# A change to a kernel

A Trainium2 kernel in raw Bass. Each change is traced through the code before it is run; then its result is given, and at the end why.

## The inputs

From the reference program:

~~~python
kernel_name = 'mk_flamingo_gated_d1_seqx_r8_75d11d'
~~~

The reference program's inputs, by name, type and shape:

~~~text
x: float32 [4, 512, 128]
ctx_1024: float32 [4, 77, 128]
mask_BxS2_bk0: bool [4, 77]
g_xattn: float32 [1]
g_ffn: float32 [1]
L0_xattn_W_Q: float32 [128, 128]
L0_xattn_b_Q: float32 [128]
L0_xattn_W_K: float32 [128, 128]
L0_xattn_b_K: float32 [128]
L0_xattn_W_V: float32 [128, 128]
L0_xattn_b_V: float32 [128]
L0_xattn_W_O: float32 [128, 128]
L0_xattn_b_O: float32 [128]
L0_ffn_Wr: float32 [128, 8]
L0_ffn_Wg: float32 [8, 128, 64]
L0_ffn_Wu: float32 [8, 128, 64]
L0_ffn_Wd: float32 [8, 64, 128]
L0_ffn_Sg: float32 [128, 128]
L0_ffn_Su: float32 [128, 128]
L0_ffn_Sd: float32 [128, 128]
L0_ffn_expert_bias: float32 [8]
~~~

## The kernel

This version passes the check below. Parts that the changes do not touch are left out, as marked.

~~~python
from contextlib import ExitStack
import concourse.bass as bass
from concourse import mybir
F32 = mybir.dt.float32
F32R = mybir.dt.float32r
U8 = mybir.dt.uint8
ALU = mybir.AluOpType
ACT = mybir.ActivationFunctionType
AX = mybir.AxisListType
P = 128
B = 4
S = 512
D = 128
NT = S // P
H = 16
DH = D // H
LK = 77
G = 4
HG = H // G
GR = HG * DH
TERMS = 3
KR = TERMS * GR
MR = 2 * HG
GK = HG * LK
HALF = 2 * GK
NC = 5
CH = 2 * NC
GS = 436
E = 8
FE = 64
EC = E * FE // P
FC = EC + 1
EPS = 1e-5
QB = 3
PR = 4
HR = 4
LAG = 2
CHUNKS = CH * B
FFN = FC * B
MAX_RUN = [2, 2, 2, 2, 2, 1, 1]
MAXJ = [(0, 6), (6, 12), (12, 16)]
def chunk_rows(c):
    return min(P, HALF - P * c)
def kx_parts(half, c):
    parts = []
    if P * c < GK:
        parts.append((2 * half, 2 * half * GS + P * c))
    if P * c + chunk_rows(c) > GK:
        parts.append((2 * half + 1, 2 * half * GS + P + P * c))
    return parts
STEP = {
    "ln1_stats": [None, None, 0, 6], "ln1_apply": [None, None, 1, 8],
    "t1": [None, None, 2, 12], "xnt": [None, None, 1, 12], "q": [None, None, 3, 14],
    "qh": [None, None, 2, 12], "ql": [None, None, 4, 14],
    "k": [None, None, 4, 14], "kx": [None, None, 4, 14], "v": [None, 3, 5, 14], "vr": [1, 5, 8, 16],
    "mx": [None, 0, 9, 20], "split_max": [None, 6, 16, 26], "mt": [None, 7, 17, 27],
    "inverse0": [9, 16, 25, 37], "normalise0": [10, 18, 27, 39], "inverse1": [12, 22, 31, None], "normalise1": [14, 24, 33, None],
    "last_normalise": [41, 42],
# ... lines 59 to 62 left out
}
def due(stage, step):
    return [b for b, at in enumerate(STEP[stage]) if at == step]
def max_due(step):
    return [(b, n) for b in range(B) if STEP["mx"][b] is not None and 0 <= step - STEP["mx"][b] < len(MAX_RUN)
            for n in range(sum(MAX_RUN[:step - STEP["mx"][b]]), sum(MAX_RUN[:step - STEP["mx"][b] + 1]))]
def repeats_due(step):
    return [(b, i) for b in range(B) for i in range(3) if STEP["vr"][b] is not None and STEP["vr"][b] + i == step]
def drain_order():
    order = [("k", 0), ("k", 1), ("v", 0)] + [("mx", 0, n) for n in range(3 * NT)] + [("mt", 0)]
    for step in range(CHUNKS + FFN):
        if step >= CHUNKS:
            order.append(("up", step - CHUNKS))
        order += [("mx", b, n) for b, n in max_due(step)]
        for stage in ("mt", "k", "v"):
            order += [(stage, b) for b in due(stage, step)]
        order += [("vr", b, i) for b, i in repeats_due(step)]
        order += [("rt", b) for b in due("rt", step)]
    return order
DRAIN = {use: n for n, use in enumerate(drain_order())}
def ffn_chunk(n):
    b, k = n // FC, n % FC
    return b, (k - 1) % FC if b < B - 1 else k
def build(nc, x, ctx, mask, mask_t, g_att, g_ffn, w_q, b_q, b_qx, w_k, b_k, w_v, b_v, w_o, b_o,
          w_r, w_g, w_u, w_d, s_g, s_u, s_d, e_bias, out):
    with ExitStack() as stack:
        def sb(name, shape, dt=F32):
            return stack.enter_context(nc.sbuf_tensor(name, shape, dt))
        def ps(name):
            return stack.enter_context(nc.psum_tensor(name, [P, 512], F32))
        def sem(name):
            return stack.enter_context(nc.semaphore(name))
        X = sb("X", [P, B, NT, D])
        XR = sb("XR", [P, B, NT, D])
        CTX = sb("CTX", [LK, B, D])
        MASK8 = sb("MASK8", [LK, B, LK], U8); MASKT = sb("MASKT", [LK, B], U8)
        WQ = sb("WQ", [D, D]); WK = sb("WK", [D, D]); WV = sb("WV", [D, D]); WO = sb("WO", [D, D])
        BQ = sb("BQ", [D, 1]); BV = sb("BV", [D, 1]); BO = sb("BO", [P, D])
        BK = sb("BK", [KR, G]); BQX = sb("BQX", [KR, G])
        GATES = sb("GATES", [P, 2]); TG = sb("TG", [P, 2])
        WR = sb("WR", [D, E]); EB = sb("EB", [P, E])
        WGU = sb("WGU", [D, 2, FC * P])
        WD = sb("WD", [P, FC, D])
        ID = sb("ID", [P, P])
        NEG_HALF = sb("NEG_HALF", [P, NT]); EULER = sb("EULER", [P, NT])
        RANK = sb("RANK", [P, E])
        WKX = sb("WKX", [D, G, TERMS, GR])
        WOG = sb("WOG", [D, D])
        BVB = sb("BVB", [D, P])
        BIAS = sb("BIAS", [P, D])
        SEL = sb("SEL", [LK, 3, LK], F32R)
        BD = sb("BD", [P, NC, H // 2, DH])
        MK = sb("MK", [KR, HG])
        MI = sb("MI", [P, HG])
        MIH = sb("MIH", [2 * H, H])
        SELE0 = sb("SELE0", [2 * E, E])
        SELE = sb("SELE", [2 * E, E, FE], F32R)
        WGUH = sb("WGUH", [D, 2, FC * P], F32R); WGUL = sb("WGUL", [D, 2, FC * P], F32R)
        WRX = sb("WRX", [D, 2, E], F32R)
        WDG = sb("WDG", [P, FC, D])
        INV = sb("INV", [LK, B, LK]); RV = sb("RV", [LK, B])
        NV = sb("NV", [LK, B]); NV1 = sb("NV1", [LK, B]); RNV = sb("RNV", [LK, B])
        VC = sb("VC", [LK, B]); ALLM = sb("ALLM", [LK, B]); VE = sb("VE", [LK, B])
        AI = sb("AI", [LK, B, 2, LK])
        CT = sb("CT", [D, B, 2, LK])
        ST1 = sb("ST1", [P, B, NT, 6]); MV1 = sb("MV1", [P, B, NT, 2])
        VE1 = sb("VE1", [P, B, NT]); RS1 = sb("RS1", [P, B, NT])
        XN = sb("XN", [P, 2, NT, D]); XNT = sb("XNT", [D, 2, S])
        QH = sb("QH", [D, 2, S], F32R); QL = sb("QL", [D, 2, S], F32R)
        QX = sb("QX", [KR + MR, QB, G, S], F32R)
        KF = sb("KF", [KR, 2, G, LK]); KS = sb("KS", [KR, 2, G, LK], F32R)
        KX = sb("KX", [KR + MR, QB, G * GS], F32R)
        VF = sb("VF", [LK, 2, 2, D // 2])
        VRH = sb("VRH", [LK, 2, 4, D // 2], F32R); VRL = sb("VRL", [LK, 2, 2, D // 2], F32R)
        VBD = sb("VBD", [P, QB, NC, 2, P])
        MX = sb("MX", [P, B, NT, H])
        MHL = sb("MHL", [P, B, NT, G, 2, HG], F32R)
        MT = sb("MT", [2 * H, 2, S], F32R)
        PROB = sb("PROB", [P, PR, S])
        LD = sb("LD", [P, S]); RD = sb("RD", [P, S])
        AT = sb("AT", [D, S])
# ... lines 144 to 147 left out
        WQX = PROB[:, 0, 0:TERMS * D].rearrange("p (g j r) -> p g j r", g=G, j=TERMS)
        IND = X2L[0:2 * H].rearrange("p b s -> p (b s)")[:, S:S + H * LK]
        LG = sb("LG", [P, B, NT, E]); LG2 = sb("LG2", [P, B, NT, E])
        EQ = sb("EQ", [P, B, 2, NT, E]); CA = sb("CA", [P, B, 2, NT, E]); OH = sb("OH", [P, B, 2, NT, E])
        M12 = sb("M12", [P, B, 2, NT]); RK = sb("RK", [P, B, 2, NT])
        DM = sb("DM", [P, B, NT]); EX = sb("EX", [P, B, NT]); SM = sb("SM", [P, B, NT])
        W1 = sb("W1", [P, B, NT]); W2 = sb("W2", [P, B, NT])
        RA = sb("RA", [P, B, NT, E]); RB = sb("RB", [P, B, NT, E]); RW = sb("RW", [P, B, NT, E])
        RHL = sb("RHL", [P, B, NT, 2, E], F32R)
        RWT = sb("RWT", [2 * E, B, S], F32R)
        AR = sb("AR", [P, 2, S])
        SL, HID, OUT = XNT, PROB, XN
# ... lines 160 to 163 left out
        post = ps("post")
# ... lines 165 to 173 left out
        const_ready = sem("const_ready")
        xb_ready = sem("xb_ready"); rs1_ready = sem("rs1_ready"); rs2_ready = sem("rs2_ready")
        ex_ready = sem("ex_ready"); wffn_ready = sem("wffn_ready")
        dve = sem("dve")
        prep = sem("prep")
        var1_ready = sem("var1_ready"); xn_ready = sem("xn_ready"); ql_ready = sem("ql_ready")
        ct_ready = sem("ct_ready"); ks_ready = sem("ks_ready"); vr_ready = sem("vr_ready")
        mhl_ready = sem("mhl_ready")
        bias_ready = sem("bias_ready")
        drained = sem("drained")
# ... lines 184 to 193 left out
        filled = sem("filled")
# ... lines 195 to 200 left out
        CONST_ID, CONST_PAD, CONST_BD, CONST_RANK = 1, 2, 4, 5
        Q0_BANK = [sring[0], sring[1], acc[0], acc[1]]
        block = stack.enter_context(nc.Block())
        def tok(ap, b):
            return ap.rearrange("b (p t) d -> b p t d", t=NT)[b]
        def col(ap):
            return ap.rearrange("(p o) -> p o", o=1)
        def on_all(ap, n):
            return ap.rearrange("(o k) -> o k", o=1).to_broadcast([n, ap.shape[0]])
# ... lines 210 to 220 left out
            def send_q(b):
                if b >= QB:
                    sp.wait_ge(s_done, CH * (b - QB + 1))
                sp.wait_ge(qh_ready, b)
                for term, src in enumerate((QH, QH, QL)):
                    if src is QL:
                        sp.wait_ge(ql_ready, b)
                    for g in range(G):
                        rows = slice(GR * g, GR * g + GR)
                        sp.dma_start(QX[GR * term:GR * term + GR, b % QB, g, :].bitcast(F32),
                                     src[rows, b % 2, :].bitcast(F32)).then_inc(d_q[b], 16)
            def send_max(b):
                if b >= QB:
                    sp.wait_ge(s_done, CH * (b - QB + 1))
                sp.wait_ge(drained, DRAIN[("mt", b)] + 1)
                for g in range(G):
                    sp.dma_start(QX[KR:KR + MR, b % QB, g, :].bitcast(F32),
                                 MT[MR * g:MR * g + MR, b % 2, :].bitcast(F32)).then_inc(d_m[b], 16)
# ... lines 239 to 261 left out
        def _(pool):
            steps = [0]
            def step(ins):
                steps[0] += 1
                ins.then_inc(pool_step, 1)
                pool.wait_ge(pool_step, steps[0])
# ... lines 268 to 274 left out
            def rstd(mv, ve, rs, b, ready):
                step(pool.tensor_scalar(ve[:, b], mv[:, b, :, 1], EPS, None, ALU.add))
                pool.tensor_tensor(rs[:, b], ve[:, b], NEG_HALF[:], ALU.pow).then_inc(ready, 1)
# ... lines 278 to 286 left out
            pool.affine_select(out=BD[:], in_=BD[:], compare_op=ALU.is_ge, fill=0.0, base=LK - 1,
                               pattern=[[-P, NC], [LK, H // 2], [0, DH]], channel_multiplier=-1).then_inc(const_ready, 2)
            pool.dma_start(GATES[:, 0:1], on_all(g_att, P)).then_inc(d_gate, 16)
            pool.dma_start(GATES[:, 1:2], on_all(g_ffn, P)).then_inc(d_gate, 16)
# ... lines 291 to 294 left out
            for e in range(E):
                last = pool.memset(RANK[:, e:e + 1], float(E - e))
                if e < E - 1:
                    step(last)
            last.then_inc(const_ready, 1)
            def residual_bias(b):
                pool.wait_ge(d_x[b], 16)
                pool.wait_ge(bias_ready, 1)
                pool.tensor_tensor(XR[:, b], X[:, b], BIAS[:].unsqueeze(1).to_broadcast([P, NT, D]), ALU.add).then_inc(xb_ready, 1)
            pool.wait_ge(d_ffn, 16 * 7)
            pool.tensor_copy(WGUH[:], WGU[:]).then_inc(wffn_ready, 1)
            pool.tensor_copy(WRX[:, 0], WR[:]).then_inc(wffn_ready, 1)
            pool.wait_ge(wffn_ready, 2)
            pool.tensor_tensor(WRX[:, 1], WR[:], WRX[:, 0].bitcast(F32), ALU.subtract).then_inc(wffn_ready, 1)
            pool.tensor_tensor(WGUL[:], WGU[:], WGUH[:].bitcast(F32), ALU.subtract).then_inc(wffn_ready, 1)
            pool.wait_ge(tanh_ready, 1)
            pool.tensor_scalar(WDG[:], WD[:], TG[:, 1:2], None, ALU.mult).then_inc(wffn_ready, 1)
            pool.wait_ge(var1_ready, 3)
            rstd(MV1, VE1, RS1, 2, rs1_ready)
            pool.wait_ge(var1_ready, 4)
            rstd(MV1, VE1, RS1, 3, rs1_ready)
            residual_bias(0)
            for now in range(CHUNKS + FFN):
                for b in due("project", now):
                    if b + 1 < B:
                        residual_bias(b + 1)
                for b in due("residual", now):
                    pool.wait_ge(var2_ready, b + 1)
                    rstd(MV2, VE2, RS2, b, rs2_ready)
                for b in due("pick", now):
# ... lines 325 to 327 left out
        def _(act):
# ... lines 329 to 333 left out
            def repeated(wx, w):
                return act.activation(wx, w[:].rearrange("p (g r) -> p g r", g=G).unsqueeze(2).to_broadcast([D, G, TERMS, GR]), ACT.Copy)
            act.wait_ge(d_wq, 16)
            repeated(WQX, WQ).then_inc(wqx_ready, 1)
            act.wait_ge(d_wk, 16)
            repeated(WKX[:], WK).then_inc(wqx_ready, 1)
            def xnt(b):
                act.wait_ge(t1_done, b + 1)
                if b == 2:
                    act.wait_ge(q0_done, G)
                if b == 3:
                    act.wait_ge(q_done, 1)
                act.activation(XNT[:, b % 2], pre[:], ACT.Copy).then_inc(xnt_ready, 1)
            def qh(b):
                act.wait_ge(q_done, b)
                if b >= 3:
                    act.wait_ge(d_q[b - 2], 16 * TERMS * G)
                act.activation(QH[:, b % 2], pre[:], ACT.Identity, bias=BQ[:]).then_inc(qh_ready, 1)
            def first_context(pair):
                act.wait_ge(ct_done, pair + 1)
                act.activation(CT[:, 2 * pair:2 * pair + 2].rearrange("p b a k -> p (b a k)"), post[:, 0:4 * LK], ACT.Copy).then_inc(ct_ready, 1)
            def first_queries(g):
                act.wait_ge(q0_done, g + 1)
                act.activation(QX[0:KR, 0, g], Q0_BANK[g][0:KR, :], ACT.Identity, bias=BQX[:, g:g + 1]).then_inc(q0h_ready, 1)
            def indicator(s):
                act.activation(KX[KR:KR + MR, s].rearrange("p (g c) -> p g c", g=G)[:, :, 0:GK]
                               .rearrange("p g (h k) -> p g h k", h=HG),
                               MI[KR:KR + MR, :].unsqueeze(1).unsqueeze(3).to_broadcast([MR, G, HG, LK]),
                               ACT.Copy).then_inc(ind_ready, 1)
            def kx(b, heads=range(HG)):
                act.wait_ge(ks_ready, b + 1)
                if b >= QB:
                    act.wait_ge(s_done, CH * (b - QB + 1))
                for h in heads:
                    act.activation(KX[0:KR, b % QB].rearrange("p (g c) -> p g c", g=G)[:, :, LK * h:LK * h + LK],
                                   KS[:, b % 2].bitcast(F32), ACT.Copy, scale=MK[:, h:h + 1]).then_inc(kx_ready, 1)
            def exp(n):
                rows = chunk_rows(n % NC)
                act.wait_ge(s_done, n + 1)
                if n >= PR:
                    act.wait_ge(pv_done, n - PR + 1)
                act.activation(PROB[0:rows, n % PR], sring[n % 2][0:rows, :], ACT.Exp, scale=DH ** -0.5).then_inc(exp_ready, 1)
            def inverse(b, half):
                n = 2 * b + half
                num, den = (slice(0, 64), slice(64, P)) if half == 0 else (slice(64, P), slice(0, 64))
                act.wait_ge(pv_done, NC * (n + 1))
                act.activation(LD[num], acc[n % 2][den, :], ACT.Ln).then_inc(ln_ready, 1)
                act.wait_ge(ln_ready, n + 1)
                if n >= 2:
                    act.wait_ge(at_ready, n - 1)
                act.activation(RD[num], LD[num], ACT.Exp, scale=-1.0).then_inc(rd_ready, 1)
            def x2h(b):
                act.wait_ge(t2_done, b + 1)
                act.activation(X2H[:, b], post[:], ACT.Copy).then_inc(x2h_ready, 1)
# ... lines 388 to 408 left out
            def silu(n):
                act.wait_ge(gate_done, n + 1)
                if n >= 2:
                    act.wait_ge(drained, DRAIN[("up", n - 2)] + 1)
                act.activation(SL[:, n % 2], sring[n % 2][:], ACT.Silu).then_inc(silu_ready, 1)
# ... lines 414 to 431 left out
        def _(v):
            steps = [0]
            def step(ins):
                steps[0] += 1
                ins.then_inc(dve, 1)
                v.wait_ge(dve, steps[0])
            def mark(ins):
                steps[0] += 1
                ins.then_inc(dve, 1)
                return steps[0]
            def stats(src, st, mv, b, ready):
                for t in range(NT):
                    m = mark(v.bn_stats(st[:, b, t], src[:, b, t]))
                v.wait_ge(dve, m)
                for t in range(NT):
                    last = v.bn_aggr(mv[:, b, t], st[:, b, t])
                    if t < NT - 1:
                        mark(last)
                last.then_inc(ready, 1)
            def ln1_stats(b):
                v.wait_ge(d_x[b], 16)
                stats(X, ST1, MV1, b, var1_ready)
            def ln1_apply(b):
                v.wait_ge(rs1_ready, b + 1)
                if b >= 2:
                    v.wait_ge(t1_done, b - 1)
                for t in range(NT):
                    v.tensor_scalar(XN[:, b % 2, t], X[:, b, t], MV1[:, b, t, 0:1], RS1[:, b, t:t + 1],
                                    ALU.subtract, ALU.mult).then_inc(xn_ready, 1)
            def ql(b):
                v.wait_ge(q_done, b)
                v.wait_ge(qh_ready, b)
                if b >= 3:
                    v.wait_ge(d_q[b - 2], 16 * TERMS * G)
                v.scalar_tensor_tensor(QL[:, b % 2], pre[:], BQ[:], QH[:, b % 2].bitcast(F32), ALU.add, ALU.subtract).then_inc(ql_ready, 1)
            def first_queries(g):
                lo = slice(2 * GR, KR)
                v.wait_ge(q0h_ready, g + 1)
                v.scalar_tensor_tensor(QX[lo, 0, g], Q0_BANK[g][lo, :], BQX[lo, g:g + 1], QX[lo, 0, g].bitcast(F32),
                                       ALU.add, ALU.subtract).then_inc(q0l_ready, 1)
            def full(use):
                v.wait_ge(filled, DRAIN[use] + 1)
                return dring[DRAIN[use] % 2]
            def keys_k(b):
                bank = full(("k", b))
                v.tensor_tensor(KF[:, b % 2], bank[0:KR, 0:GK].rearrange("p (g k) -> p g k", g=G),
                                BK[:].unsqueeze(2).to_broadcast([KR, G, LK]), ALU.add).then_inc(drained, 1)
                v.wait_ge(drained, DRAIN[("k", b)] + 1)
                if b >= 2:
                    v.wait_ge(kx_ready, HG * (b - 1))
                step(v.tensor_copy(KS[:, b % 2], KF[:, b % 2]))
                lo = slice(GR, 2 * GR)
                v.tensor_tensor(KS[lo, b % 2], KF[lo, b % 2], KS[lo, b % 2].bitcast(F32), ALU.subtract).then_inc(ks_ready, 1)
            def keys_v(b):
                bank = full(("v", b))
                v.tensor_scalar(VF[:, b % 2], bank[0:LK, 0:D].rearrange("p (a c) -> p a c", a=2), VE[:, b:b + 1], None, ALU.mult).then_inc(drained, 1)
                v.wait_ge(drained, DRAIN[("v", b)] + 1)
                if b >= 2:
                    v.wait_ge(filled, DRAIN[("vr", b - 2, 2)] + 1)
                mark(v.tensor_copy(VRH[:, b % 2, 0:4:3], VF[:, b % 2]))
                step(v.tensor_copy(VRH[:, b % 2, 1:3], VE[:, b:b + 1].unsqueeze(2).to_broadcast([LK, 2, D // 2])))
                v.tensor_tensor(VRL[:, b % 2], VF[:, b % 2], VRH[:, b % 2, 0:4:3].bitcast(F32), ALU.subtract).then_inc(vr_ready, 1)
            def keys_vr(b, i):
                bank = full(("vr", b, i))
                first, last = 2 * i, min(2 * i + 2, NC)
                if i == 0 and b >= QB:
                    v.wait_ge(pv_done, CH * (b - QB + 1))
                v.tensor_tensor(VBD[:, b % QB, first:last].rearrange("p c a (t n) -> p c (a t) n", t=2),
                                bank[:, 0:(last - first) * 2 * P].rearrange("p (c q n) -> p c q n", q=4, n=P // 2),
                                BD[:, first:last].rearrange("p c h d -> p c (h d)").unsqueeze(2).to_broadcast([P, last - first, 4, P // 2]),
                                ALU.mult).then_inc(drained, 1)
            def maximum(b, n):
                bank = full(("mx", b, n))
                h0, h1 = MAXJ[n % 3]
                v.tensor_reduce(MX[:, b, n // 3, h0:h1], bank[:, 0:(h1 - h0) * LK].rearrange("p (h k) -> p h k", k=LK), AX.X, ALU.max).then_inc(drained, 1)
            def split_max(b):
                v.wait_ge(drained, DRAIN[("mx", b, 3 * NT - 1)] + 1)
                mx = MX[:, b].rearrange("p t (g r) -> p (t g) r", g=G)
                hl = MHL[:, b].rearrange("p t g m r -> p (t g) m r")
                step(v.tensor_scalar(hl[:, :, 0, :], mx, -1.0, None, ALU.mult))
                v.scalar_tensor_tensor(hl[:, :, 1, :], mx, -1.0, hl[:, :, 0, :].bitcast(F32), ALU.mult, ALU.subtract).then_inc(mhl_ready, 1)
            def max_rows(b):
                bank = full(("mt", b))
                if b == 2:
                    v.wait_ge(s_done, CH)
                if b == 3:
                    v.wait_ge(d_m[1], 16 * G)
                v.tensor_copy(MT[:, b % 2], bank[0:2 * H, :]).then_inc(drained, 1)
            def normalise(b, half):
                n = 2 * b + half
                num = slice(0, 64) if half == 0 else slice(64, P)
                v.wait_ge(rd_ready, n + 1)
                if b >= 1:
                    v.wait_ge(o_done, b)
                v.tensor_tensor(AT[num], acc[n % 2][num, :], RD[num], ALU.mult).then_inc(at_ready, 1)
            def last_normalise(part):
                n = 2 * B - 1
                num, den, toks = slice(64, P), slice(0, 64), slice(S // 2 * part, S // 2 * (part + 1))
                v.wait_ge(pv_done, NC * (n + 1))
                v.wait_ge(at_ready, n - 1)
                step(v.reciprocal(RD[num, toks], acc[n % 2][den, toks]))
                v.wait_ge(o_done, B - 1)
                last = v.tensor_tensor(AT[num, toks], acc[n % 2][num, toks], RD[num, toks], ALU.mult)
                if part == 0:
                    mark(last)
                else:
                    last.then_inc(at_ready, 1)
            def residual(b):
                v.wait_ge(o_done, b + 1)
                v.wait_ge(xb_ready, b + 1)
                v.tensor_tensor(XR[:, b].rearrange("p t d -> p (t d)"), post[:], XR[:, b].rearrange("p t d -> p (t d)"), ALU.add).then_inc(x1_ready, 1)
                v.wait_ge(x1_ready, b + 1)
                stats(XR, ST2, MV2, b, var2_ready)
            def ln2_apply(b):
                v.wait_ge(rs2_ready, b + 1)
                if b >= 1:
                    v.wait_ge(t2_done, b)
                for t in range(NT):
                    v.tensor_scalar(XN2[:, t], XR[:, b, t], MV2[:, b, t, 0:1], RS2[:, b, t:t + 1],
                                    ALU.subtract, ALU.mult).then_inc(xn2_ready, 1)
            def x2l(b):
                v.wait_ge(x2h_ready, b + 1)
                v.tensor_tensor(X2L[:, b], post[:], X2H[:, b].bitcast(F32), ALU.subtract).then_inc(x2l_ready, 1)
            def over_experts(a):
                return a.unsqueeze(2).to_broadcast([P, NT, E])
            def over_tiles(a):
                return a.unsqueeze(1).to_broadcast([P, NT, E])
            def pick(b, k, logits):
                step(v.tensor_reduce(M12[:, b, k], logits, AX.X, ALU.max))
                step(v.tensor_tensor(EQ[:, b, k], logits, over_experts(M12[:, b, k]), ALU.is_equal))
                step(v.tensor_tensor(CA[:, b, k], EQ[:, b, k], over_tiles(RANK[:]), ALU.mult))
                step(v.tensor_reduce(RK[:, b, k], CA[:, b, k], AX.X, ALU.max))
                step(v.tensor_tensor(OH[:, b, k], over_tiles(RANK[:]), over_experts(RK[:, b, k]), ALU.is_equal))
            def logit_sum(b):
                v.wait_ge(lg_done, b + 1)
                v.tensor_reduce(LG2[:, b], post[:, 0:NT * 2 * E].rearrange("p (t m e) -> p t e m", t=NT, m=2), AX.X, ALU.add).then_inc(lg_ready, 1)
            def first_pick(b):
                v.wait_ge(lg_ready, b + 1)
                v.wait_ge(const_ready, CONST_RANK)
                step(v.tensor_tensor(LG[:, b], LG2[:, b], over_tiles(EB[:]), ALU.add))
                pick(b, 0, LG[:, b])
                step(v.scalar_tensor_tensor(LG2[:, b], OH[:, b, 0], -3.0e38, LG[:, b], ALU.mult, ALU.add))
            def second_pick(b):
                pick(b, 1, LG2[:, b])
                v.tensor_tensor(DM[:, b], M12[:, b, 1], M12[:, b, 0], ALU.subtract).then_inc(dm_ready, 1)
            def route_weights(b):
                v.wait_ge(ex_ready, b + 1)
                step(v.tensor_scalar(SM[:, b], EX[:, b], 1.0, None, ALU.add))
                step(v.reciprocal(W1[:, b], SM[:, b]))
                step(v.tensor_tensor(W2[:, b], EX[:, b], W1[:, b], ALU.mult))
                mark(v.tensor_tensor(RA[:, b], OH[:, b, 0], over_experts(W1[:, b]), ALU.mult))
                step(v.tensor_tensor(RB[:, b], OH[:, b, 1], over_experts(W2[:, b]), ALU.mult))
                step(v.tensor_tensor(RW[:, b], RA[:, b], RB[:, b], ALU.add))
                step(v.tensor_copy(RHL[:, b, :, 0], RW[:, b]))
                v.tensor_tensor(RHL[:, b, :, 1], RW[:, b], RHL[:, b, :, 0].bitcast(F32), ALU.subtract).then_inc(rhl_ready, 1)
            def finish_rows(b):
                v.wait_ge(y_done, b + 1)
                if b >= 2:
                    v.wait_ge(d_out[b - 2], 16)
                bank = y_bank[b % 2]
                v.tensor_tensor(OUT[:, b % 2].rearrange("p t d -> p (t d)"), bank[:], XR[:, b].rearrange("p t d -> p (t d)"), ALU.add).then_inc(out_ready, 1)
            v.wait_ge(const_ready, CONST_ID)
            v.tensor_reduce(MK[:], ID[0:KR, 0:KR].rearrange("p (j h d) -> p h j d", j=TERMS, h=HG), AX.XY, ALU.add).then_inc(prep, 1)
            v.tensor_reduce(MI[KR:KR + MR], ID[KR:KR + MR, KR:KR + MR].rearrange("p (j h) -> p h j", h=HG), AX.X, ALU.add).then_inc(prep, 1)
            v.tensor_reduce(MIH[:].rearrange("p (g h) -> p g h", g=G), ID[0:2 * H, 0:2 * H].rearrange("p (g j h) -> p g h j", g=G, j=2), AX.X, ALU.add).then_inc(prep, 1)
            v.tensor_reduce(SELE0[:], ID[0:2 * E, 0:2 * E].rearrange("p (j e) -> p e j", j=2), AX.X, ALU.add).then_inc(prep, 1)
            v.tensor_copy(SEL[:], ID[0:LK, 0:LK].unsqueeze(1).to_broadcast([LK, 3, LK])).then_inc(prep, 1)
            v.wait_ge(prep, PREP_SELE0)
            v.tensor_copy(SELE[:], SELE0[:].unsqueeze(2).to_broadcast([2 * E, E, FE])).then_inc(prep, 1)
            ln1_stats(0)
            v.wait_ge(d_mask, 32)
# ... lines 603 to 607 left out
            mark(v.tensor_scalar(ALLM[:], NV1[:], 0.0, None, ALU.is_equal))
            step(v.tensor_scalar(NV1[:], NV1[:], 1.0, None, ALU.max))
            ident = ID[0:LK, 0:LK].unsqueeze(1).to_broadcast([LK, B, LK])
            mark(v.tensor_copy(AI[:, :, 1], ident))
            step(v.reciprocal(RNV[:], NV1[:]))
            step(v.tensor_tensor(RV[:], RNV[:], VC[:], ALU.mult))
            def mixing(b0, b1):
                for b in range(b0, b1):
                    mark_a = mark(v.scalar_tensor_tensor(AI[:, b, 0], ID[0:LK, 0:LK], VC[:, b:b + 1], ID[0:LK, 0:LK], ALU.mult, ALU.mult))
                v.wait_ge(dve, mark_a)
                for b in range(b0, b1):
                    last = v.scalar_tensor_tensor(AI[:, b, 0], INV[:, b], RV[:, b:b + 1], AI[:, b, 0], ALU.mult, ALU.add)
                    if b < b1 - 1:
                        mark(last)
                last.then_inc(prep, 1)
            mixing(0, 2)
            ln1_stats(1)
            mixing(2, B)
            mark(v.tensor_tensor(VE[:], VC[:], ALLM[:], ALU.add))
            first_queries(0)
            ln1_apply(1)
            v.wait_ge(d_bk, 48)
            keys_k(0)
            for g in range(1, G):
                first_queries(g)
            keys_k(1)
            keys_v(0)
            for n in range(3 * NT):
                maximum(0, n)
                if n == 1:
                    ql(1)
            split_max(0)
            max_rows(0)
            v.wait_ge(const_ready, CONST_BD)
            def hidden(n):
                b, c = ffn_chunk(n)
                bank = full(("up", n))
                if n < HR:
                    v.wait_ge(pv_done, CHUNKS - HR + n + 1)
                elif (n - HR) % FC < FC - 1:
                    v.wait_ge(y_chunk, (n - HR) - (n - HR) // FC + 1)
# ... lines 649 to 661 left out
            for now in range(CHUNKS + FFN):
# ... lines 663 to 675 left out
                for _ in due("wo", now):
                    v.wait_ge(tanh_ready, 1)
                    v.wait_ge(d_att, 64)
                    v.tensor_scalar(WOG[:], WO[:], TG[:, 0:1], None, ALU.mult).then_inc(prep, 1)
                    v.tensor_copy(BVB[:], BV[:].to_broadcast([D, P])).then_inc(prep, 1)
                for _ in due("bias", now):
                    v.wait_ge(bo_done, 1)
                    v.scalar_tensor_tensor(BIAS[:], BO[:], TG[:, 0:1], post[:, 0:D], ALU.mult, ALU.add).then_inc(bias_ready, 1)
                for b in due("mt", now):
                    max_rows(b)
                for b in due("k", now):
                    keys_k(b)
                for b in due("v", now):
                    keys_v(b)
                for b, i in repeats_due(now):
                    keys_vr(b, i)
                for b in due("residual", now):
# ... lines 693 to 720 left out
        def _(pe):
            def drained_bank(use):
                n = DRAIN[use]
                if n >= 2:
                    pe.wait_ge(drained, n - 1)
                return dring[n % 2]
            def t1(b):
                pe.wait_ge(xn_ready, NT * (b + 1))
                if b == 1:
                    pe.wait_ge(xnt_ready, 1)
                if b >= 2:
                    pe.wait_ge(qh_ready, b - 1)
                    pe.wait_ge(ql_ready, b - 1)
                for t in range(NT):
                    last = pe.transpose(pre[:, P * t:P * t + P], XN[:, b % 2, t], ID[:])
                last.then_inc(t1_done, 1)
            def q(b):
                pe.wait_ge(xnt_ready, b + 1)
                pe.matmul(pre[:], WQ[:], XNT[:, b % 2], start=True, stop=True).then_inc(q_done, 1)
            def context(pair):
                if pair > 0:
                    pe.wait_ge(ct_ready, pair)
                for b in (2 * pair, 2 * pair + 1):
                    at = 2 * LK * (b - 2 * pair)
                    last = pe.matmul(post[:, at:at + 2 * LK], CTX[:, b], AI[:, b].rearrange("p a k -> p (a k)"), start=True, stop=True)
                last.then_inc(ct_done, 1)
            def first_queries(g):
                pe.matmul(Q0_BANK[g][0:KR, :], WQX[:, g].rearrange("p j r -> p (j r)"), XNT[:, 0], start=True, stop=True).then_inc(q0_done, 1)
            def keys_k(b):
                bank = drained_bank(("k", b))
                pe.wait_ge(ct_ready, b // 2 + 1)
                for g in range(G):
                    last = pe.matmul(bank[0:KR, LK * g:LK * g + LK], WKX[:, g].rearrange("p a r -> p (a r)"), CT[:, b, 0],
                                     start=True, stop=True)
                last.then_inc(filled, 1)
            def keys_v(b):
                bank = drained_bank(("v", b))
                pe.matmul(bank[0:LK, 0:D], CT[:, b, 1], WV[:], start=True, stop=True).then_inc(filled, 1)
            def keys_vr(b, i):
                bank = drained_bank(("vr", b, i))
                pe.wait_ge(vr_ready, b + 1)
                sel = SEL[:].rearrange("p a k -> p (a k)")
                for c in range(2 * i, min(2 * i + 2, NC)):
                    at = P * c % LK
                    both = bank[:, 2 * P * (c - 2 * i):2 * P * (c - 2 * i + 1)]
                    pe.matmul(both, sel[:, at:at + P], VRH[:, b % 2].rearrange("p a n -> p (a n)"), start=True, stop=False)
                    last = pe.matmul(both.rearrange("p (q n) -> p q n", q=4)[:, 0:4:3], sel[:, at:at + P], VRL[:, b % 2],
                                     start=False, stop=True)
                last.then_inc(filled, 1)
            def maximum(b, n):
                bank = drained_bank(("mx", b, n))
                t = n // 3
                h0, h1 = MAXJ[n % 3]
                h = h0
                while h < h1:
                    g, end = h // HG, min(h1, (h // HG + 1) * HG)
                    at = GS * g + LK * (h - HG * g)
                    last = pe.matmul(bank[:, LK * (h - h0):LK * (end - h0)], QX[0:KR, b % QB, g, P * t:P * t + P],
                                     KX[0:KR, b % QB, at:at + LK * (end - h)], start=True, stop=True)
                    h = end
                last.then_inc(filled, 1)
            def max_rows(b):
                bank = drained_bank(("mt", b))
                pe.wait_ge(mhl_ready, b + 1)
                for t in range(NT):
                    last = pe.transpose(bank[0:2 * H, P * t:P * t + P], MHL[:, b, t].rearrange("p g m r -> p (g m r)").bitcast(F32), ID[:])
                last.then_inc(filled, 1)
# ... lines 788 to 802 left out
            def weigh(n):
                b, i = n // CH, n % CH
                half, c = i // NC, i % NC
                rows = chunk_rows(c)
                if c == 0 and 2 * b + half >= 2:
                    pe.wait_ge(at_ready, 2 * b + half - 1)
                pe.wait_ge(exp_ready, n + 1)
                last = pe.matmul(acc[(2 * b + half) % 2][:], VBD[0:rows, b % QB, c, half], PROB[0:rows, n % PR],
                                 start=(c == 0), stop=(c == NC - 1))
                last.then_inc(pv_done, 1)
            def project(b):
                pe.wait_ge(at_ready, 2 * b + 2)
                pe.wait_ge(*((lg_ready, b) if b >= 1 else (bias_ready, 1)))
                for t in range(NT):
                    last = pe.matmul(post[:, D * t:D * t + D], AT[:, P * t:P * t + P], WOG[:], start=True, stop=True)
                last.then_inc(o_done, 1)
            def t2(b):
                pe.wait_ge(xn2_ready, NT * (b + 1))
                for t in range(NT):
                    last = pe.transpose(post[:, P * t:P * t + P], XN2[:, t], ID[:])
                last.then_inc(t2_done, 1)
            def logits(b):
                pe.wait_ge(x2l_ready, b + 1)
                if b == 0:
                    pe.wait_ge(wffn_ready, 3)
                for t in range(NT):
                    toks = slice(P * t, P * t + P)
                    at = 2 * E * t
                    pe.matmul(post[:, at:at + 2 * E], X2H[:, b, toks], WRX[:].rearrange("d m e -> d (m e)"), start=True, stop=False)
                    last = pe.matmul(post[:, at:at + E], X2L[:, b, toks], WRX[:, 0], start=False, stop=True)
                last.then_inc(lg_done, 1)
            def routing_rows(b):
                pe.wait_ge(rhl_ready, b + 1)
                bank = drained_bank(("rt", b))
                for t in range(NT):
                    last = pe.transpose(bank[0:2 * E, P * t:P * t + P], RHL[:, b, t].rearrange("p m e -> p (m e)").bitcast(F32), ID[:])
                last.then_inc(filled, 1)
            def split_product(bank, w, c, b, done):
                at = slice(P * c, P * c + P)
                for k, (wt, xt) in enumerate(((WGUH, X2H), (WGUH, X2L), (WGUL, X2H))):
                    last = pe.matmul(bank[:], wt[:, w, at], xt[:, b], start=(k == 0), stop=(k == 2))
                last.then_inc(done, 1)
# ... lines 845 to 898 left out
            keys_k(1)
            t1(1)
            pe.wait_ge(d_wv, 16)
            keys_v(0)
            pe.wait_ge(prep, PREP_AI2)
            context(1)
            q(1)
# ... lines 906 to 909 left out
            max_rows(0)
            pe.wait_ge(drained, DRAIN[("mt", 0)] + 1)
            pe.wait_ge(const_ready, CONST_PAD)
            for now in range(CHUNKS + FFN + LAG):
                if now < CHUNKS:
                    if now % CH == 0:
                        pe.wait_ge(ind_ready, now // CH + 1)
                        if now > 0:
                            pe.wait_ge(d_m[now // CH], 16 * G)
# ... lines 919 to 931 left out
                    q(b)
                for _ in due("bo", now):
                    pe.wait_ge(prep, PREP_BVB)
                    pe.wait_ge(ct_ready, 2)
                    pe.matmul(post[:, 0:D], BVB[:], WOG[:], start=True, stop=True).then_inc(bo_done, 1)
                for b in due("project", now):
                    project(b)
# ... lines 939 to 941 left out
                    max_rows(b)
                for b in due("k", now):
                    keys_k(b)
                for b in due("v", now):
                    keys_v(b)
                for b in due("logits", now):
                    logits(b)
                for b, i in repeats_due(now):
# ... lines 950 to 956 left out
def kernel(**inputs):
# ... lines 958 to 966 left out
    for name in names:
# ... lines 968 to 975 left out
        for i, a in enumerate(views):
            arrays[f"in{i}_{name}"] = a
            args.append(nc.dram_tensor(f"in{i}_{name}", a.shape, mybir.dt.from_np(a.dtype), kind="ExternalInput").ap())
    result = nc.dram_tensor("out_0", (B, S, D), F32, kind="ExternalOutput").ap()
# ... lines 980 to 982 left out
~~~

## The check

Each version is built for the chip and then run in the instruction-level simulator with its race detector on. The run must end, and the outputs must be finite and agree with the reference within bounds. A version can fail by a data race, a semaphore race, a deadlock, NaN or inf, wrong values, a read of memory that it has not written, or a refusal by the build. The simulator fills memory that was never written with NaN and refuses most reads of bytes that still belong to an earlier tile. The race detector takes semaphore waits and drains, with what follows from them, as order. Queue order serves between TensorE's matmuls and transposes, except in the row-tile case below; on another engine it does not order a compute instruction's write after an earlier compute instruction's read, whatever the distance. It also counts as data races, when nothing orders them, two engines on one PSUM bank and 32-partition quadrant, reads included; two matmuls from different row tiles of one tiling mode into one bank and quadrant; and two Pool instructions in which different Q7 cores both read or both write the same 16 partitions, the cores being counted from each operand's start partition. A wait on an engine's compute instruction covers its earlier compute instructions. Most reads of SBUF or PSUM bytes last written under another tensor's name are refused, padding included.

## Change 1, to the kernel above

~~~diff
--- before.py
+++ after.py
@@ -52,7 +52,7 @@
     "ln1_stats": [None, None, 0, 6], "ln1_apply": [None, None, 1, 8],
     "t1": [None, None, 2, 12], "xnt": [None, None, 1, 12], "q": [None, None, 3, 14],
     "qh": [None, None, 2, 12], "ql": [None, None, 4, 14],
-    "k": [None, None, 4, 14], "kx": [None, None, 4, 14], "v": [None, 3, 5, 14], "vr": [1, 5, 8, 16],
+    "k": [None, None, 4, 14], "kx": [None, None, 4, 14], "vr": [1, 5, 8, 16], "den": [None, None, None, 16],
     "mx": [None, 0, 9, 20], "split_max": [None, 6, 16, 26], "mt": [None, 7, 17, 27],
     "inverse0": [9, 16, 25, 37], "normalise0": [10, 18, 27, 39], "inverse1": [12, 22, 31, None], "normalise1": [14, 24, 33, None],
     "last_normalise": [41, 42],
@@ -67,14 +67,14 @@
     return [(b, n) for b in range(B) if STEP["mx"][b] is not None and 0 <= step - STEP["mx"][b] < len(MAX_RUN)
             for n in range(sum(MAX_RUN[:step - STEP["mx"][b]]), sum(MAX_RUN[:step - STEP["mx"][b] + 1]))]
 def repeats_due(step):
-    return [(b, i) for b in range(B) for i in range(3) if STEP["vr"][b] is not None and STEP["vr"][b] + i == step]
+    return [(b, i) for b in range(B) for i in range(2) if STEP["vr"][b] + i == step]
 def drain_order():
-    order = [("k", 0), ("k", 1), ("v", 0)] + [("mx", 0, n) for n in range(3 * NT)] + [("mt", 0)]
+    order = [("k", 0), ("k", 1)] + [("mx", 0, n) for n in range(3 * NT)] + [("mt", 0)]
     for step in range(CHUNKS + FFN):
         if step >= CHUNKS:
             order.append(("up", step - CHUNKS))
         order += [("mx", b, n) for b, n in max_due(step)]
-        for stage in ("mt", "k", "v"):
+        for stage in ("mt", "k"):
             order += [(stage, b) for b in due(stage, step)]
         order += [("vr", b, i) for b, i in repeats_due(step)]
         order += [("rt", b) for b in due("rt", step)]
@@ -110,7 +110,8 @@
         WOG = sb("WOG", [D, D])
         BVB = sb("BVB", [D, P])
         BIAS = sb("BIAS", [P, D])
-        SEL = sb("SEL", [LK, 3, LK], F32R)
+        SEL = sb("SEL", [LK, 3, LK])
+        VER = sb("VER", [P, NC, B])
         BD = sb("BD", [P, NC, H // 2, DH])
         MK = sb("MK", [KR, HG])
         MI = sb("MI", [P, HG])
@@ -124,7 +125,7 @@
         NV = sb("NV", [LK, B]); NV1 = sb("NV1", [LK, B]); RNV = sb("RNV", [LK, B])
         VC = sb("VC", [LK, B]); ALLM = sb("ALLM", [LK, B]); VE = sb("VE", [LK, B])
         AI = sb("AI", [LK, B, 2, LK])
-        CT = sb("CT", [D, B, 2, LK])
+        CTK = sb("CTK", [D, B, LK]); CTV = sb("CTV", [D, B, 3 * LK])
         ST1 = sb("ST1", [P, B, NT, 6]); MV1 = sb("MV1", [P, B, NT, 2])
         VE1 = sb("VE1", [P, B, NT]); RS1 = sb("RS1", [P, B, NT])
         XN = sb("XN", [P, 2, NT, D]); XNT = sb("XNT", [D, 2, S])
@@ -132,8 +133,6 @@
         QX = sb("QX", [KR + MR, QB, G, S], F32R)
         KF = sb("KF", [KR, 2, G, LK]); KS = sb("KS", [KR, 2, G, LK], F32R)
         KX = sb("KX", [KR + MR, QB, G * GS], F32R)
-        VF = sb("VF", [LK, 2, 2, D // 2])
-        VRH = sb("VRH", [LK, 2, 4, D // 2], F32R); VRL = sb("VRL", [LK, 2, 2, D // 2], F32R)
         VBD = sb("VBD", [P, QB, NC, 2, P])
         MX = sb("MX", [P, B, NT, H])
         MHL = sb("MHL", [P, B, NT, G, 2, HG], F32R)
@@ -177,7 +176,7 @@
         dve = sem("dve")
         prep = sem("prep")
         var1_ready = sem("var1_ready"); xn_ready = sem("xn_ready"); ql_ready = sem("ql_ready")
-        ct_ready = sem("ct_ready"); ks_ready = sem("ks_ready"); vr_ready = sem("vr_ready")
+        ct_ready = sem("ct_ready"); cv_ready = sem("cv_ready"); ks_ready = sem("ks_ready"); ver_ready = sem("ver_ready"); den_ready = sem("den_ready")
         mhl_ready = sem("mhl_ready")
         bias_ready = sem("bias_ready")
         drained = sem("drained")
@@ -301,6 +300,13 @@
                 pool.wait_ge(d_x[b], 16)
                 pool.wait_ge(bias_ready, 1)
                 pool.tensor_tensor(XR[:, b], X[:, b], BIAS[:].unsqueeze(1).to_broadcast([P, NT, D]), ALU.add).then_inc(xb_ready, 1)
+            def denominators(b):
+                if b == 0:
+                    pool.wait_ge(ver_ready, 1)
+                if b >= QB:
+                    pool.wait_ge(pv_done, CH * (b - QB + 1))
+                pool.tensor_tensor(VBD[:, b % QB].rearrange("p c a (t n) -> p c (a t) n", t=2)[:, :, 1:3], BD[:].rearrange("p c h d -> p c (h d)").unsqueeze(2).to_broadcast([P, NC, 2, D // 2]),
+                                   VER[:, :, b:b + 1].unsqueeze(3).to_broadcast([P, NC, 2, D // 2]), ALU.mult).then_inc(den_ready, 1)
             pool.wait_ge(d_ffn, 16 * 7)
             pool.tensor_copy(WGUH[:], WGU[:]).then_inc(wffn_ready, 1)
             pool.tensor_copy(WRX[:, 0], WR[:]).then_inc(wffn_ready, 1)
@@ -309,15 +315,21 @@
             pool.tensor_tensor(WGUL[:], WGU[:], WGUH[:].bitcast(F32), ALU.subtract).then_inc(wffn_ready, 1)
             pool.wait_ge(tanh_ready, 1)
             pool.tensor_scalar(WDG[:], WD[:], TG[:, 1:2], None, ALU.mult).then_inc(wffn_ready, 1)
+            pool.wait_ge(const_ready, CONST_RANK)
+            denominators(0)
             pool.wait_ge(var1_ready, 3)
             rstd(MV1, VE1, RS1, 2, rs1_ready)
+            denominators(1)
             pool.wait_ge(var1_ready, 4)
             rstd(MV1, VE1, RS1, 3, rs1_ready)
             residual_bias(0)
+            denominators(2)
             for now in range(CHUNKS + FFN):
                 for b in due("project", now):
                     if b + 1 < B:
                         residual_bias(b + 1)
+                for b in due("den", now):
+                    denominators(b)
                 for b in due("residual", now):
                     pool.wait_ge(var2_ready, b + 1)
                     rstd(MV2, VE2, RS2, b, rs2_ready)
@@ -351,7 +363,13 @@
                 act.activation(QH[:, b % 2], pre[:], ACT.Identity, bias=BQ[:]).then_inc(qh_ready, 1)
             def first_context(pair):
                 act.wait_ge(ct_done, pair + 1)
-                act.activation(CT[:, 2 * pair:2 * pair + 2].rearrange("p b a k -> p (b a k)"), post[:, 0:4 * LK], ACT.Copy).then_inc(ct_ready, 1)
+                pairs = slice(2 * pair, 2 * pair + 2)
+                both = post[:, 0:4 * LK].rearrange("p (b a k) -> p b a k", b=2, a=2)
+                act.activation(CTK[:, pairs], both[:, :, 0], ACT.Copy).then_inc(ct_ready, 1)
+                act.activation(CTV[:, pairs].rearrange("p b (r k) -> p b r k", r=3),
+                               both[:, :, 1].unsqueeze(2).to_broadcast([D, 2, 3, LK]), ACT.Copy).then_inc(cv_ready, 1)
+                if pair == 1:
+                    act.activation(VER[:].rearrange("p c b -> p (c b)"), post[:, 4 * LK:4 * LK + NC * B], ACT.Copy).then_inc(ver_ready, 1)
             def first_queries(g):
                 act.wait_ge(q0_done, g + 1)
                 act.activation(QX[0:KR, 0, g], Q0_BANK[g][0:KR, :], ACT.Identity, bias=BQX[:, g:g + 1]).then_inc(q0h_ready, 1)
@@ -482,23 +500,14 @@
                 step(v.tensor_copy(KS[:, b % 2], KF[:, b % 2]))
                 lo = slice(GR, 2 * GR)
                 v.tensor_tensor(KS[lo, b % 2], KF[lo, b % 2], KS[lo, b % 2].bitcast(F32), ALU.subtract).then_inc(ks_ready, 1)
-            def keys_v(b):
-                bank = full(("v", b))
-                v.tensor_scalar(VF[:, b % 2], bank[0:LK, 0:D].rearrange("p (a c) -> p a c", a=2), VE[:, b:b + 1], None, ALU.mult).then_inc(drained, 1)
-                v.wait_ge(drained, DRAIN[("v", b)] + 1)
-                if b >= 2:
-                    v.wait_ge(filled, DRAIN[("vr", b - 2, 2)] + 1)
-                mark(v.tensor_copy(VRH[:, b % 2, 0:4:3], VF[:, b % 2]))
-                step(v.tensor_copy(VRH[:, b % 2, 1:3], VE[:, b:b + 1].unsqueeze(2).to_broadcast([LK, 2, D // 2])))
-                v.tensor_tensor(VRL[:, b % 2], VF[:, b % 2], VRH[:, b % 2, 0:4:3].bitcast(F32), ALU.subtract).then_inc(vr_ready, 1)
             def keys_vr(b, i):
                 bank = full(("vr", b, i))
-                first, last = 2 * i, min(2 * i + 2, NC)
+                first, last = 4 * i, min(4 * i + 4, NC)
                 if i == 0 and b >= QB:
                     v.wait_ge(pv_done, CH * (b - QB + 1))
-                v.tensor_tensor(VBD[:, b % QB, first:last].rearrange("p c a (t n) -> p c (a t) n", t=2),
-                                bank[:, 0:(last - first) * 2 * P].rearrange("p (c q n) -> p c q n", q=4, n=P // 2),
-                                BD[:, first:last].rearrange("p c h d -> p c (h d)").unsqueeze(2).to_broadcast([P, last - first, 4, P // 2]),
+                v.tensor_tensor(VBD[:, b % QB, first:last].rearrange("p c a (t n) -> p c (a t) n", t=2)[:, :, 0:4:3],
+                                bank[:, 0:(last - first) * D].rearrange("p (c a n) -> p c a n", a=2, n=D // 2),
+                                BD[:, first:last].rearrange("p c h d -> p c (h d)").unsqueeze(2).to_broadcast([P, last - first, 2, D // 2]),
                                 ALU.mult).then_inc(drained, 1)
             def maximum(b, n):
                 bank = full(("mx", b, n))
@@ -608,9 +617,10 @@
             mark(v.tensor_scalar(ALLM[:], NV1[:], 0.0, None, ALU.is_equal))
             step(v.tensor_scalar(NV1[:], NV1[:], 1.0, None, ALU.max))
             ident = ID[0:LK, 0:LK].unsqueeze(1).to_broadcast([LK, B, LK])
-            mark(v.tensor_copy(AI[:, :, 1], ident))
             step(v.reciprocal(RNV[:], NV1[:]))
+            mark(v.tensor_tensor(VE[:], VC[:], ALLM[:], ALU.add))
             step(v.tensor_tensor(RV[:], RNV[:], VC[:], ALU.mult))
+            mark(v.tensor_tensor(AI[:, :, 1], ident, VE[:].unsqueeze(2).to_broadcast([LK, B, LK]), ALU.mult))
             def mixing(b0, b1):
                 for b in range(b0, b1):
                     mark_a = mark(v.scalar_tensor_tensor(AI[:, b, 0], ID[0:LK, 0:LK], VC[:, b:b + 1], ID[0:LK, 0:LK], ALU.mult, ALU.mult))
@@ -623,7 +633,6 @@
             mixing(0, 2)
             ln1_stats(1)
             mixing(2, B)
-            mark(v.tensor_tensor(VE[:], VC[:], ALLM[:], ALU.add))
             first_queries(0)
             ln1_apply(1)
             v.wait_ge(d_bk, 48)
@@ -631,7 +640,6 @@
             for g in range(1, G):
                 first_queries(g)
             keys_k(1)
-            keys_v(0)
             for n in range(3 * NT):
                 maximum(0, n)
                 if n == 1:
@@ -685,8 +693,6 @@
                     max_rows(b)
                 for b in due("k", now):
                     keys_k(b)
-                for b in due("v", now):
-                    keys_v(b)
                 for b, i in repeats_due(now):
                     keys_vr(b, i)
                 for b in due("residual", now):
@@ -739,10 +745,15 @@
                 pe.matmul(pre[:], WQ[:], XNT[:, b % 2], start=True, stop=True).then_inc(q_done, 1)
             def context(pair):
                 if pair > 0:
-                    pe.wait_ge(ct_ready, pair)
+                    pe.wait_ge(cv_ready, pair)
                 for b in (2 * pair, 2 * pair + 1):
                     at = 2 * LK * (b - 2 * pair)
                     last = pe.matmul(post[:, at:at + 2 * LK], CTX[:, b], AI[:, b].rearrange("p a k -> p (a k)"), start=True, stop=True)
+                if pair == 1:
+                    for c in range(NC):
+                        at = P * c % LK
+                        last = pe.matmul(post[:, 4 * LK + B * c:4 * LK + B * c + B], SEL[:].rearrange("p a k -> p (a k)")[:, at:at + P], VE[:],
+                                         start=True, stop=True)
                 last.then_inc(ct_done, 1)
             def first_queries(g):
                 pe.matmul(Q0_BANK[g][0:KR, :], WQX[:, g].rearrange("p j r -> p (j r)"), XNT[:, 0], start=True, stop=True).then_inc(q0_done, 1)
@@ -750,22 +761,15 @@
                 bank = drained_bank(("k", b))
                 pe.wait_ge(ct_ready, b // 2 + 1)
                 for g in range(G):
-                    last = pe.matmul(bank[0:KR, LK * g:LK * g + LK], WKX[:, g].rearrange("p a r -> p (a r)"), CT[:, b, 0],
+                    last = pe.matmul(bank[0:KR, LK * g:LK * g + LK], WKX[:, g].rearrange("p a r -> p (a r)"), CTK[:, b],
                                      start=True, stop=True)
                 last.then_inc(filled, 1)
-            def keys_v(b):
-                bank = drained_bank(("v", b))
-                pe.matmul(bank[0:LK, 0:D], CT[:, b, 1], WV[:], start=True, stop=True).then_inc(filled, 1)
             def keys_vr(b, i):
                 bank = drained_bank(("vr", b, i))
-                pe.wait_ge(vr_ready, b + 1)
-                sel = SEL[:].rearrange("p a k -> p (a k)")
-                for c in range(2 * i, min(2 * i + 2, NC)):
+                pe.wait_ge(cv_ready, b // 2 + 1)
+                for c in range(4 * i, min(4 * i + 4, NC)):
                     at = P * c % LK
-                    both = bank[:, 2 * P * (c - 2 * i):2 * P * (c - 2 * i + 1)]
-                    pe.matmul(both, sel[:, at:at + P], VRH[:, b % 2].rearrange("p a n -> p (a n)"), start=True, stop=False)
-                    last = pe.matmul(both.rearrange("p (q n) -> p q n", q=4)[:, 0:4:3], sel[:, at:at + P], VRL[:, b % 2],
-                                     start=False, stop=True)
+                    last = pe.matmul(bank[:, D * (c - 4 * i):D * (c - 4 * i + 1)], CTV[:, b, at:at + P], WV[:], start=True, stop=True)
                 last.then_inc(filled, 1)
             def maximum(b, n):
                 bank = drained_bank(("mx", b, n))
@@ -806,6 +810,11 @@
                 rows = chunk_rows(c)
                 if c == 0 and 2 * b + half >= 2:
                     pe.wait_ge(at_ready, 2 * b + half - 1)
+                if i == 0:
+                    pe.wait_ge(den_ready, b + 1)
+                    pe.wait_ge(drained, DRAIN[("vr", b, 0)] + 1)
+                if i == NC - 1:
+                    pe.wait_ge(drained, DRAIN[("vr", b, 1)] + 1)
                 pe.wait_ge(exp_ready, n + 1)
                 last = pe.matmul(acc[(2 * b + half) % 2][:], VBD[0:rows, b % QB, c, half], PROB[0:rows, n % PR],
                                  start=(c == 0), stop=(c == NC - 1))
@@ -899,7 +908,6 @@
             keys_k(1)
             t1(1)
             pe.wait_ge(d_wv, 16)
-            keys_v(0)
             pe.wait_ge(prep, PREP_AI2)
             context(1)
             q(1)
@@ -932,7 +940,7 @@
                     q(b)
                 for _ in due("bo", now):
                     pe.wait_ge(prep, PREP_BVB)
-                    pe.wait_ge(ct_ready, 2)
+                    pe.wait_ge(ver_ready, 1)
                     pe.matmul(post[:, 0:D], BVB[:], WOG[:], start=True, stop=True).then_inc(bo_done, 1)
                 for b in due("project", now):
                     project(b)
@@ -942,8 +950,6 @@
                     max_rows(b)
                 for b in due("k", now):
                     keys_k(b)
-                for b in due("v", now):
-                    keys_v(b)
                 for b in due("logits", now):
                     logits(b)
                 for b, i in repeats_due(now):
~~~

### Trace

1. Hunks in order.
- STEP drops "v", adds "den" (b=3 at 16). `repeats_due` gives two repeats. `drain_order` drops the "v" uses.
- SEL becomes F32; VER [P,5,4] is new. CT splits into CTK and CTV (three copies of 77). VF, VRH and VRL go.
- Semaphores: cv_ready, ver_ready and den_ready in, vr_ready out.
- Pool gains `denominators(b)`, writing VBD quarters 1 and 2. ACT `first_context` writes CTK, CTV and VER.
- DVE loses `keys_v`. `keys_vr` writes VBD quarters 0 and 3. VE moves up and scales AI[:, :, 1].
- PE `context(1)` adds five SEL matmuls into post. `keys_vr` multiplies CTV by WV. `weigh` gains waits. The bo matmul waits on ver_ready.

2. Space. CT took 2464 bytes per partition; VF, VRH and VRL took 1024+2048+1024 = 4096. CTK takes 1232, CTV 3696, VER 80. The net is 5008-6560 = -1552 bytes, so SBUF use falls. No bank is added; two more semaphores is a small growth.

3. Is VE ready for its new reader? `step(v.reciprocal(RNV[:], NV1[:]))` comes before VE. ALLM is older than `step(... NV1 ...)`, whose wait covers it. VC has its writer in lines left out, but the old RV read it at the same depth. VE is marked, then `step(... RV ...)` waits for a count above VE's, and only then does AI[:, :, 1] read VE. Mixing's final `prep` increment follows on DVE, so PE's PREP_AI2 wait covers AI, VE and SEL. The number of prep increments is unchanged.

4. Values of V. AI[k, b, k'] = I[k,k']·VE[k,b], so `context` gives CTX[k',d]·VE[k'], the row scaling that `keys_v` used to apply. CTV holds this three times, 231 columns. The offsets P*c % 77 are 0, 51, 25, 76, 50; the largest end is 204, inside 231. Column at+p is key (P*c+p) % 77, matching the old selection. Both operands are fp32, so precision does not fall.

5. Denominators. The old VRH order was V, VE, VE, V. `keys_vr` writes `[:, :, 0:4:3]`, shape [P,c,2,64], from `bank[:, 0:(last - first) * D]`: c=4 fills 512 columns, exactly one bank, and the second repeat fills 128. Pool writes `[:, :, 1:3]`, [P,5,2,64], from BD and VER broadcast to the same shape, all SBUF. VER[p,c,b] = VE[(P*c+p)%77, b] from SEL, with all 128 partitions written. Every VBD byte that `weigh` reads has a writer.

6. post bank. The context outputs end at 308 and the new ones at 328, below 512. Each group is one start=True, stop=True matmul, so clearing written bits harms no partial sum. Does PE overwrite post during an ACT read? Context(1) waits `cv_ready, 1`, which is raised by the second ACT read and covers the first. In pair 1 ACT reads three times; bo waits `ver_ready, 1`, the last. DVE reads post only after bo_done. ACT's read starts after ct_done, on the last SEL matmul.

7. CTK and CTV consumers. `keys_k` waits ct_ready b//2+1; `keys_vr` waits cv_ready b//2+1, giving 1,1,2,2. ct_ready can fire before CTV is written, but only CTK is read behind it. WV keeps `pe.wait_ge(d_wv, 16)` ahead of the loop.

8. Drain ring. The order begins k0, k1, mx(0,0): n=0,1,2, banks 0,1,0. mx(0,0) waits drained 1, which is k0's drain. In the loop b=0 has vr at 1 and 2, b=1 at 5 and 6, b=2 at 8 and 9, b=3 at 16 and 17. Both engines use `repeats_due`, and k and v keep their relative places, so fills and drains still match. The removed PE `keys_v(0)` wait protected only its bank; context(1) has its own waits. The removed DVE waits protected VRH and VF, which no longer exist.

9. VBD ordering. `weigh` at i=0 waits den_ready b+1 and vr(b,0), which covers chunks 0 to 3; at i=4 it waits vr(b,1), before chunk 4 is first read. Half 1 comes later. Reuse of slot 0 by b=3: DVE and Pool both wait pv_done 10, after weigh(9) at step 11. Pool and DVE may write one slot together, but in disjoint 256-byte pieces. Could these count as overlapping? Quarters {1,2} and {0,3} share no byte, and SBUF has no bank rule like PSUM's.

10. BD and VER on Pool. `pool.wait_ge(const_ready, CONST_RANK)` is 5, the total after ID, PAD, BD (+2) and RANK; it covers the BD writes. VER is behind ver_ready 1, and later batches follow on the same queue. All operands start at partition 0, so each Q7 core stays on its own partitions.

11. Deadlock. weigh(0) at now=2 needs denominators(0), which sits behind `tanh_ready` on Pool. ACT's tanh is in lines left out. Yet `t1(2)`, also at PE step 2, needs xn_ready 12, hence rs1_ready 3, issued on Pool after that same tanh wait; the dependence already existed at that step. denominators(0) itself needs context(1), ahead of PE's loop. denominators(1) needs DVE's ln1_stats(2) of step 0, while weigh(10) is at 12.

12. denominators(2) stands behind residual_bias(0), which waits bias_ready. weigh(20) is at step 22. DVE's normalise at 18 waits o_done 1, and project(0) waits bias_ready, so the bias must be done before. Could Pool deadlock for b=3? Its den is at 16, weigh(30) is at 32, and pv_done 10 arrives at 11. No cycle shows.

13. Shapes on ACT. `both[:, :, 0]` is [D,2,77], as CTK's pair is. CTV's view is [D,2,3,77] against the same broadcast: three free dims. VER flattens to 20 columns. The new SEL matmul is fp32 on both sides with K=77, M=128, N=4, and nothing mixes F32R with F32.

14. Weighing. The riskiest new access is Pool's write to VBD, concurrent with DVE and reused for b=3. It is closed by `pool.wait_ge(pv_done, CH * (b - QB + 1))` on the write side and `pe.wait_ge(den_ready, b + 1)` on the read side. Parts of kernel, scores, hidden and down are left out; the printed lines show no fault. The forecast is a pass.

Verdict before the run: it passes the check (chance of passing: 84 in 100).

### Result

The version passed the check. It also gave the right result on a Trainium2 chip.

## Why change 1 passed

A near version produced NaN or inf:

~~~text
NonfiniteError: dt.float32@acc1_set:[[512, 64], [1, 512]]_acted has 15077 nan elements, 46.0113525390625%
~~~

From that version to this one:

~~~diff
--- before.py
+++ after.py
@@ -306,5 +306,5 @@
                 if b >= QB:
                     pool.wait_ge(pv_done, CH * (b - QB + 1))
-                pool.tensor_tensor(VBD[:, b % QB, :, :, D // 2:], BD[:].rearrange("p c h d -> p c (h d)").unsqueeze(2).to_broadcast([P, NC, 2, D // 2]),
+                pool.tensor_tensor(VBD[:, b % QB].rearrange("p c a (t n) -> p c (a t) n", t=2)[:, :, 1:3], BD[:].rearrange("p c h d -> p c (h d)").unsqueeze(2).to_broadcast([P, NC, 2, D // 2]),
                                    VER[:, :, b:b + 1].unsqueeze(3).to_broadcast([P, NC, 2, D // 2]), ALU.mult).then_inc(den_ready, 1)
             pool.wait_ge(d_ffn, 16 * 7)
@@ -506,5 +506,5 @@
                 if i == 0 and b >= QB:
                     v.wait_ge(pv_done, CH * (b - QB + 1))
-                v.tensor_tensor(VBD[:, b % QB, first:last, :, 0:D // 2],
+                v.tensor_tensor(VBD[:, b % QB, first:last].rearrange("p c a (t n) -> p c (a t) n", t=2)[:, :, 0:4:3],
                                 bank[:, 0:(last - first) * D].rearrange("p (c a n) -> p c a n", a=2, n=D // 2),
                                 BD[:, first:last].rearrange("p c h d -> p c (h d)").unsqueeze(2).to_broadcast([P, last - first, 2, D // 2]),
~~~

The change now writes `VBD` from two engines, and the easiest thing to lose was which 64 columns of each half carry the denominators. The code's own rule is in `inverse`: half 0 takes `num, den` as partitions 0 to 63 and 64 to 127, and half 1 swaps them. `weigh` uses `VBD[0:rows, b % QB, c, half]` as the stationary operand, so its columns become the partitions of `acc`.

Flattened by `(a t)`, the quarters must be value, denominator, denominator, value. The passing lines give this: Pool writes `[:, :, 1:3]` and DVE writes `[:, :, 0:4:3]`.

The near version wrote `D // 2:` and `0:D // 2` for both halves. Half 1 then had values in columns 0 to 63, exactly where `acc[n % 2][den, :]` looks for its sums. `ACT.Ln` took attention values there, which can be negative, and produced NaN. The message fits: `acc1_set` is half 1's bank, `[[512, 64], [1, 512]]` is 64 partitions by 512, and 15077 of 32768 elements is 46.01 percent, as values of mixed sign would give. That the instruction is this `Ln` is likely; the message prints the bank, the shape, `_acted` and the count, not the instruction.

Ordering is held by `pe.wait_ge(den_ready, b + 1)`, the two `drained` waits in `weigh`, and the `pv_done` waits before slot reuse.

The trace in hindsight. Step 5 decided it: it recovered the old order "V, VE, VE, V" and matched both new slices to it. It did not follow the columns on into `inverse`, where a wrong order becomes NaN.

Step 8 is false in "k and v keep their relative places": the "v" uses are gone from `drain_order`. What keeps its relative order is "k" and "vr".

The other recounted figures hold: -1552 bytes, offsets 0, 51, 25, 76, 50 with largest end 204, post columns ending at 308 and 328, `CONST_RANK` 5.

The steps at which `weigh` runs (steps 9, 11 and 12) rest on left-out loop lines and `LAG`; VC's writer in step 3 is left out too. The pass settles the deadlock doubts of steps 11 and 12 for the simulator; the separate chip run gave the right result.

To carry over. When one write of a matmul's stationary operand is split between two engines, map each written column block to its output partitions and check it against every reader's slice for each half, especially where the halves swap numerator and denominator.
